# A change to a kernel

A Trainium2 kernel in raw Bass for eight cores. Each change is traced through the code before it is run; then its result is given, and at the end why.

## The inputs

From the reference program:

~~~python
kernel_name = 'mk_seq_preln_d1_jaxref_1024_e91f5b'
~~~

The reference program's inputs, by name, type and shape, before any split over the cores:

~~~text
L0_attn_x: float32 [8, 2048, 1024]
L0_attn_time_decay: float32 [1024]
L0_attn_time_first: float32 [1024]
L0_attn_time_mix_k: float32 [1, 1, 1024]
L0_attn_time_mix_v: float32 [1, 1, 1024]
L0_attn_time_mix_r: float32 [1, 1, 1024]
L0_attn_W_key: float32 [1024, 1024]
L0_attn_W_value: float32 [1024, 1024]
L0_attn_W_receptance: float32 [1024, 1024]
L0_attn_W_output: float32 [1024, 1024]
L0_ffn_router_w: float32 [1024, 16]
L0_ffn_router_bias: float32 [16]
L0_ffn_expert_gate_w: float32 [15, 1024, 512]
L0_ffn_expert_up_w: float32 [15, 1024, 512]
L0_ffn_expert_down_w: float32 [15, 512, 1024]
L0_ffn_conv_w: float32 [512, 1024, 3]
L0_ffn_shared_up_w: float32 [1024, 512]
L0_ffn_shared_down_w: float32 [512, 1024]
~~~

## The kernel

This version passes the check below. Parts that the changes do not touch are left out, as marked.

~~~python
import numpy as np
import concourse.bass as bass
import concourse.mybir as mybir
from concourse.bass_utils import run_bass_kernel_spmd
from contextlib import ExitStack
F32 = mybir.dt.float32
BF16 = mybir.dt.bfloat16
I32 = mybir.dt.int32
U32 = mybir.dt.uint32
AF = mybir.ActivationFunctionType
OP = mybir.AluOpType
AX = mybir.AxisListType
B, T, C = 8, 2048, 1024
CC = 8
NT = T // 128
NCH = 4
NU = NCH * CC
NE = 15
I = 512
ICC = 4
EPS = 1e-5
CAP = 320
NS = NE * CAP
PASSES = -(-T // CAP)
TOKTILES = [(o, min(128, CAP - o)) for o in range(0, CAP, 128)]
NTT = len(TOKTILES)
NCOL = NE * NTT
NTAB = 128 * NCOL
# ... lines 29 to 35 stand in the diff
    def __call__(self, inst, key=None):
        inst.then_inc(self.sem, 1)
        self.v += 1
        if key is not None:
# ... lines 40 to 46 stand in the diff
           ("g", s(1, 0)), ("wo", 15), ("ln2", 14), ("T2", 13), ("u", s(1, 0)),
           ("g", s(1, 1)), ("ln2", 15), ("T2", 14), ("u", s(1, 1)), ("sd", 0),
           ("g", s(1, 2)), ("T2", 15), ("sd", 1), ("u", s(1, 2)), ("lg", 3),
# ... lines 50 to 57 left out
        for ic in range(ICC):
# ... lines 59 to 65 left out
def build_one(ms, rec):
    nc = bass.Bass("TRN2", target_bir_lowering=False)
    def MS(key):
        return 1 if rec else ms[key]
# ... lines 70 to 72 left out
    wqkv_d = dram("wqkv", [CC, 128, 3 * C])
    wo_d = dram("wo", [128, CC * C])
# ... lines 75 to 80 left out
    cw_d = dram("cw", [ICC, 128, 24 * 128])
    su_d = dram("su", [128, ICC * C])
    sd_d = dram("sd", [128, ICC * C])
    rw_d = dram("rw", [128, CC * 16])
    wb_d = dram("wb_d", [len(CASTED), 128, 3 * 4096], BF16, "Internal")
    ln2_d = dram("ln2_d", [T + CAP, C], BF16, "Internal")
    l2T_d = dram("l2T_d", [NCH, 128, CC * 528], BF16, "Internal")
# ... lines 88 to 90 left out
    out_d = dram("out", [T + CAP, C], F32, "ExternalOutput")
    BASE = 16512
    pos = [BASE]
    def place(name, shape, dt, off=None):
        n = int(np.prod(shape[1:])) * (2 if dt == BF16 else 4)
        if off is None:
            off = pos[0]
            pos[0] += -(-n // 32) * 32
        return nc.alloc_sbuf_tensor_at(name, shape, dt, offset=off), off
    wqkv, o_a = place("wqkv", [128, CC, 3, CC, 128], BF16)
    mix0, o_m0 = place("mix0", [128, 3, CC, 512], BF16)
    mix1, o_m1 = place("mix1", [128, 3, CC, 512], BF16)
    mix = [mix0, mix1]
    wo, o_b = place("wo_sb", [128, CC, C], BF16)
    lnT, o_lt = place("lnT", [128, CC, 528], BF16)
    ln2T, o_l2 = place("ln2T", [128, CC, 528], BF16)
    yT0, o_y0 = place("yT0", [128, CC, 512], BF16)
    yT1, o_y1 = place("yT1", [128, CC, 512], BF16)
    yT = [yT0, yT1]
    xr0, o_x = place("xr0", [128, C], F32)
    xr1, _ = place("xr1", [128, C], F32)
    xr = [xr0, xr1]
    ln1tok, _ = place("ln1tok", [128, C], BF16)
    x1r0, o_x1 = place("x1r0", [128, C], F32)
    x1r1, _ = place("x1r1", [128, C], F32)
    x1r = [x1r0, x1r1]
    ln2tok = [place(f"ln2tok{i}", [128, C], BF16)[0] for i in range(2)]
    PQ0, o_t = place("PQ0", [128, 2, 516], F32)
    PQ1, _ = place("PQ1", [128, 2, 516], F32)
    PQ = [PQ0, PQ1]
    EV = [place(f"EV{i}", [128, 2, 512], F32)[0] for i in range(2)]
    DN, _ = place("DN", [128, 2, 512], F32)
    par, _ = place("par_sb", [128, 40], F32)
    cst, _ = place("cst_sb", [128, 80], F32)
    tri, _ = place("tri_sb", [128, 384], BF16)
    rwS, _ = place("rw_sb", [128, CC, 16], BF16)
    ewt, _ = place("ewt", [128, CC], F32)
    eut, _ = place("eut", [128, CC], F32)
    epst, _ = place("epst", [128, 1], F32)
    car, _ = place("car", [128, CC, 2], F32)
# ... lines 131 to 133 left out
    lg, _ = place("lg", [128, 4, 16], F32)
    m8, _ = place("m8", [128, 4, 8], F32)
    i8, _ = place("i8", [128, 4, 8], U32)
    oh, _ = place("oh", [128, 4, 2, 16], F32)
    ohr, _ = place("ohr", [128, 4, 2, 16], F32)
    ohb, _ = place("ohb", [128, 4, 16], BF16)
    dl, _ = place("dl", [128, 4, 20], F32)
    cnt, _ = place("cnt", [128, 16], F32)
    ssum, _ = place("ssum", [128, 4], F32)
    okt, _ = place("okt", [128, NT, 2], F32)
    kpt, _ = place("kpt", [128, NT, 2], F32)
    slt, _ = place("slt", [128, NT, 2], F32)
    ef, _ = place("ef", [128, NT, 2], F32)
    rk, _ = place("rk", [128, NT, 2], F32)
    tks, _ = place("tks", [128, NT, 2, 2], F32)
    rowi, _ = place("rowi", [128, NT, 2], I32)
    w15, _ = place("w15", [128, NT], F32)
# ... lines 151 to 161 stand in the diff
    hS = [place(f"hS{j}", [128, ICC, 512], BF16, o_y0 + 4096 * j)[0] for j in range(2)]
    hE = [place(f"hE{j}", [128, ICC, CAP], BF16, o_y1 + 2560 * j)[0] for j in range(2)]
    tabS, _ = place("tabS", [128, NCOL, 2], F32, o_y1 + 5120)
# ... lines 165 to 170 stand in the diff
    fbl, _ = place("fbl", [128, C], BF16, o_m1 + 14336)
    fbx = [place(f"fbx{j}", [128, C], F32, o_a + 4096 * j)[0] for j in range(3)]
    fidx, _ = place("fidx", [128, 2, NT], I32, o_a + 12288)
    fidx1, _ = place("fidx1", [128, NT], I32, o_a + 12416)
    fwm, _ = place("fwm", [128, NT, 2], F32, o_a + 12480)
    fz, _ = place("fz", [128, C], F32, o_a + 16384)
# ... lines 177 to 181 left out
    TRI = tri[:, 0:128]
    ONES = tri[:, 128:256]
    EYE = tri[:, 256:384]
# ... lines 185 to 196 left out
    gn = {}
    for what, a in plan:
        if what == "g":
            gn[a] = len(gn)
    with ExitStack() as st:
        sem = lambda n: st.enter_context(nc.semaphore(n))
        ps = st.enter_context(nc.psum_tensor("ps", [128, 8, 512], F32))
        pt = [ps[:, 6 + j, :].bitcast(BF16).rearrange("p (k t) -> p k t", k=CC) for j in range(2)]
        s_pe, s_dv, s_sc, s_pl = sem("s_pe"), sem("s_dv"), sem("s_sc"), sem("s_pl")
        s_par, s_cst, s_tri, s_rw, s_tk = sem("s_par"), sem("s_cst"), sem("s_tri"), sem("s_rw"), sem("s_tk")
        s_w = [sem(f"s_w{d}") for d in range(CC)]
        s_wo = sem("s_wo")
        s_x = [sem(f"s_x{i}") for i in range(2)]
        s_x0 = [sem(f"s_x0{i}") for i in range(2)]
        s_x1l = [sem(f"s_x1l{i}") for i in range(2)]
        s_x1s = [sem(f"s_x1s{i}") for i in range(2)]
        s_l2s = [sem(f"s_l2s{i}") for i in range(2)]
        s_l2T = sem("s_l2T")
        s_cw = [sem(f"s_cw{i}") for i in range(ICC)]
        s_su, s_sd = sem("s_su"), sem("s_sd")
        s_wb = [sem(f"s_wb{i}") for i in range(len(CASTED))]
        s_ew = [[sem(f"s_ew{j}_{p}") for p in range(3)] for j in range(NW)]
        s_eb = [[sem(f"s_eb{j}_{p}") for p in range(3)] for j in range(NW)]
        s_ls = [sem(f"s_ls{i}") for i in range(2)]
# ... lines 221 to 227 stand in the diff
            return e * NTT + j
        def w_here(eng, e, p):
            nth = len([f for f in range(e % NW, e + 1, NW) if (f in CASTED) == (e in CASTED)])
            eng.wait_ge((s_eb if e in CASTED else s_ew)[e % NW][p], 16 * nth)
# ... lines 232 to 234 left out
        for what, a in plan:
            if what == "sd":
                acc_order.append(("sd", a))
# ... lines 238 to 248 stand in the diff
        blk = main.enter_context(nc.Block())
        @blk.tensor
        def _(t):
            def unit(n):
                s, d, p = n // CC, n % CC, n % 2
                for b, key in enumerate(("k", "v", "r")):
                    if s == 0 and b == 0:
                        t.wait_ge(s_w[d], 16)
# ... lines 257 to 265 left out
                    for kc in range(CC):
                        mm = t.matmul(ps[:, bank, :], wqkv[:, d, b, kc, :], mix[s % 2][:, b, kc, :],
                                      start=(kc == 0), stop=(kc == CC - 1))
                    PE(mm, f"{key}{n}")
            def turn1(g):
                t.wait_ge(s_sc, MS(f"s:ln1n{g}"))
                if g >= 1:
# ... lines 273 to 278 stand in the diff
            def turn2(g):
                c, i = g // 4, g % 4
# ... lines 281 to 321 stand in the diff
                n = gn[a]
                pg = 2 * (n % 2)
                if n == 0:
                    t.wait_ge(s_sc, MS("s:e31"))
                elif n == 1:
                    t.wait_ge(s_dv, MS("v:y30"))
                else:
                    t.wait_ge(s_sc, MS(f"s:si{n - 2}"))
                if kind == "S":
                    if q == 0:
                        t.wait_ge(s_cw[ic], 16)
                    if ic == 0 and q < S_LAST:
                        t.wait_ge(s_ls[q % 2], 16 * (q // 2 + 1))
                    for kk in range(3):
                        for kc in range(CC):
                            mm = t.matmul(ps[:, pg, :], cwS[ic][:, kk * CC + kc, :], lns(q)[:, kc, 14 + kk:526 + kk],
                                          start=(kk == 0 and kc == 0), stop=(kk == 2 and kc == CC - 1))
                else:
# ... lines 340 to 345 left out
                    for kc in range(CC):
                        mm = t.matmul(ps[:, pg, 0:CAP], w_gu(q, ic, 0)[:, kc, :], xgT[q % 2][:, kc, :],
                                      start=(kc == 0), stop=(kc == CC - 1))
                PE(mm, f"g{n}")
            def up(a):
# ... lines 351 to 360 left out
                for kc in range(CC):
                    if kind == "S":
                        mm = t.matmul(ps[:, pu, :], suS[:, ic, kc, :], lns(q)[:, kc, 16:528],
                                      start=(kc == 0), stop=(kc == CC - 1))
                    else:
                        mm = t.matmul(ps[:, pu, 0:CAP], w_gu(q, ic, 1)[:, kc, :], xgT[q % 2][:, kc, :],
                                      start=(kc == 0), stop=(kc == CC - 1))
                PE(mm, f"u{n}")
            def shared_down(g):
# ... lines 370 to 376 stand in the diff
                for h in range(2):
                    for kc in range(ICC):
                        mm = t.matmul(ps[:, 4 + h, :], hS[c % 2][:, kc, 128 * i:128 * (i + 1)],
                                      sdS[:, kc, 512 * h:512 * (h + 1)], start=(kc == 0), stop=(kc == ICC - 1))
                PE(mm, f"sd{g}")
            def turn_rows(e):
                t.wait_ge(s_xg[e % 2], 16 * NTT * (e // 2 + 1))
# ... lines 384 to 392 stand in the diff
                        t.wait_ge(s_dv, MS(f"v:xt{q - 2}"))
                    for kc in range(CC):
                        mm = t.transpose(pt[q % 2][:, kc, 0:w], xg[e % 2][0:w, j, 128 * kc:128 * (kc + 1)], EYE[0:w, 0:w])
                    PE(mm, f"T{q}")
            def down(e):
                w_here(t, e, 2)
                t.wait_ge(s_dv, MS(f"v:h{gn[(('E', e), ICC - 1)]}"))
                for j, (o, w) in enumerate(TOKTILES):
                    q = ytile(e, j)
                    for h in range(2):
# ... lines 403 to 408 left out
                        for kc in range(ICC):
                            mm = t.matmul(ps[0:w, 4 + h, :], hE[e % 2][:, kc, o:o + w],
# ... lines 411 to 415 left out
            for s in range(NCH):
                for d in range(CC):
# ... lines 418 to 432 stand in the diff
                if what == "g":
                    gate(a)
                elif what == "u":
                    up(a)
# ... lines 437 to 443 stand in the diff
                    ranks(a)
                elif what == "sd":
# ... lines 446 to 451 left out
        def _(v):
# ... lines 453 to 469 left out
            def diff(s):
                if s >= 2:
                    v.wait_ge(s_pe, MS(f"t:r{8 * (s - 1) - 1}"))
                v.wait_ge(s_dv, MS(f"v:l1t{4 * s + 3}"))
# ... lines 474 to 478 left out
            def mixadd(s, b):
                settle()
                DV(v.tensor_tensor(mix[s % 2][:, b], mix[s % 2][:, b], prev, OP.add), f"x{'kvr'[b]}{s}")
# ... lines 482 to 488 stand in the diff
                d, p = n % CC, n % 2
                decay = ewt[:, d:d + 1].broadcast_to([128, 512])
# ... lines 491 to 496 stand in the diff
                v.wait_ge(s_dv, MS(f"v:ev{n}"))
                DV(v.tensor_tensor_scan(PQ[p][:, 0, 1:513], decay, EV[p][:, 0, :], car[:, d, 0:1], OP.mult, OP.add), f"P{n}")
# ... lines 499 to 504 left out
                    v.wait_ge(s_dv, MS(f"v:y{n - 1}"))
                DV(v.scalar_tensor_tensor(DN[:], EV[p][:], eut[:, d:d + 1], PQ[p][:, :, 0:512], OP.mult, OP.add), f"dn{n}")
# ... lines 507 to 523 stand in the diff
                    DV(v.max(m8[:, i, :], lg[:, i, :]))
                settle()
                for i in range(4):
                    DV(v.max_index(i8[:, i, :], m8[:, i, :], lg[:, i, :]))
                if c >= 1:
                    v.wait_ge(s_sc, MS(f"s:rex{c - 1}"))
# ... lines 530 to 538 left out
                DV(v.tensor_tensor(ohb[:], oh[:, :, 0, :], oh[:, :, 1, :], OP.add), f"oh{c}")
            def place_rows(c):
# ... lines 541 to 550 stand in the diff
                DV(v.tensor_reduce(ssum[:], dl[:, :, 0:16], AX.X, OP.add))
                v.wait_ge(s_dv, DV.v - 1)
# ... lines 553 to 579 left out
            def hmul(a):
                (kind, q), ic = a
                n = gn[a]
                v.wait_ge(s_sc, MS(f"s:si{n}"))
                v.wait_ge(s_pe, MS(f"t:u{n}"))
# ... lines 585 to 602 stand in the diff
                    q = ytile(e, j)
                    if q % 2 == 1:
                        v.wait_ge(s_pe, MS(f"t:T{q}"))
                        DV(v.tensor_copy(xgT[e % 2][:, :, o:o + w], pt[1][:, :, 0:w]), f"xt{q}")
            def yout(e):
                for j, (o, w) in enumerate(TOKTILES):
                    q = ytile(e, j)
# ... lines 610 to 616 stand in the diff
            DV(v.memset(lnT[:, :, 15:16], 0.0))
            DV(v.memset(ln2T[:, :, 0:16], 0.0), "halo")
# ... lines 619 to 629 left out
                mixmul(0, b)
                mixadd(0, b)
# ... lines 632 to 644 stand in the diff
                        if d == 3:
# ... lines 646 to 651 left out
                        if d == 6:
                            mixadd(s + 1, 1)
# ... lines 654 to 665 stand in the diff
                    place_rows(a)
                    if a == S_LAST:
# ... lines 668 to 686 left out
        def _(s_):
# ... lines 688 to 699 left out
            def first1(g):
# ... lines 701 to 706 left out
                s_.wait_ge(s_sc, SC.v)
                SC(s_.activation(scr[:, 5:6], scr[:, 1:2], AF.Copy, scale=scr[:, 4:5]))
            def stat1(g):
                s_.wait_ge(s_x[g % 2], 16 * ((g - 4) // 2 + 2))
                s_.wait_ge(s_pe, MS(f"t:T1_{g - 1}"))
                ln_stats(xr[g % 2][:], st1[g % 2], ln1tok[:])
            def norm1(g):
                s_.wait_ge(s_sc, SC.v)
                if g >= 1:
                    s_.wait_ge(s_pe, MS(f"t:T1_{g - 1}"))
# ... lines 717 to 723 stand in the diff
                    s_.wait_ge(s_pe, MS(f"t:T2_{g - 2}"))
                    s_.wait_ge(s_l2s[g % 2], 16 * (g // 2))
                ln_stats(x1r[g % 2][:], st2[g % 2], ln2tok[g % 2][:])
            def norm2(g):
                s_.wait_ge(s_sc, SC.v)
                SC(s_.activation(ln2tok[g % 2][:], x1r[g % 2][:], AF.Identity, scale=st2[g % 2][:, 4:5],
                                 bias=st2[g % 2][:, 5:6]), f"ln2n{g}")
            def land2(g):
                c, i = g // 4, g % 4
                if i == 0 and c >= 1:
                    s_.wait_ge(s_l2T, 16 * c)
                    s_.wait_ge(s_pe, MS(f"t:lg{c - 1}"))
                    s_.wait_ge(s_sc, SC.v)
                    SC(s_.activation(ln2T[:, :, 14:16], ln2T[:, :, 526:528], AF.Copy))
                if g == 0:
# ... lines 739 to 744 stand in the diff
                s_.wait_ge(s_pe, MS(f"t:k{n}"))
                SC(s_.activation(EV[n % 2][:, 1, :], ps[:, 0, :], AF.Exp), f"e{n}")
# ... lines 747 to 749 left out
            def rec_(n):
                s_.wait_ge(s_dv, MS(f"v:D{n}"))
                SC(s_.activation(ps[:, 2 + n % 2, :], ps[:, 2 + n % 2, :], AF.Ln))
                s_.wait_ge(s_sc, SC.v)
                SC(s_.activation(ps[:, 2 + n % 2, :], ps[:, 2 + n % 2, :], AF.Exp, scale=-1.0), f"rec{n}")
            def rex(c):
                s_.wait_ge(s_dv, MS(f"v:dl{c}"))
                SC(s_.activation(dl[:, :, 0:17], dl[:, :, 0:17], AF.Exp), f"rex{c}")
# ... lines 758 to 766 left out
            def land_rows(e):
                for j, (o, w) in enumerate(TOKTILES):
                    q = ytile(e, j)
                    if q % 2 == 0:
                        s_.wait_ge(s_pe, MS(f"t:T{q}"))
                        SC(s_.activation(xgT[e % 2][:, :, o:o + w], pt[0][:, :, 0:w], AF.Copy), f"xt{q}")
            def yout(e):
                for j, (o, w) in enumerate(TOKTILES):
                    q = ytile(e, j)
# ... lines 776 to 782 stand in the diff
                norm1(g)
            s_.wait_ge(s_par, 16)
            SC(s_.activation(ewt[:], par[:, 8:16], AF.Exp))
            s_.wait_ge(s_sc, SC.v)
# ... lines 787 to 790 left out
            for s in range(NCH):
                for d in range(CC):
                    n = CC * s + d
                    a, b = 4 * (s + 1), 4 * (s - 1)
# ... lines 795 to 826 stand in the diff
                    if a == 0:
                        for i in range(2):
                            s_.wait_ge(s_x1s[i], 16 * 8)
                            s_.wait_ge(s_l2s[i], 16 * 8)
# ... lines 831 to 835 left out
        def _(g_):
            pieces = [(k, p) for k in range(len(CASTED)) for p in range(3)]
# ... lines 838 to 841 left out
            def carry(n):
# ... lines 843 to 845 left out
                if CC <= n + 2 < NU:
                    g_.wait_ge(s_pl, MS(f"p:co{n + 2 - CC}"))
                    PL(g_.tensor_copy(PQ[p][:, :, 0:1], car[:, (n + 2) % CC, :].unsqueeze(2)), f"ci{n + 2}")
            def table(c):
                g_.wait_ge(s_dv, MS(f"v:rows{c}"))
                if c == 0:
                    g_.wait_ge(s_t0, 16)
# ... lines 853 to 856 left out
            def expert_w(e):
# ... lines 858 to 866 stand in the diff
                    else:
                        g_.wait_ge(s_pe, MS(f"t:d{ytile(e - NW, NTT - 1)}_1"))
                    g_.dma_start(wt[e % NW][:, 4096 * p:4096 * (p + 1)], ew_d[e][:, 4096 * p:4096 * (p + 1)]
                                 ).then_inc(s_ew[e % NW][p], 16)
# ... lines 871 to 877 stand in the diff
                    g_.wait_ge(s_pe, MS(f"t:T{ytile(e - 2, NTT - 1)}"))
                for j, (o, w) in enumerate(TOKTILES):
                    q = ytile(e, j)
                    g_.indirect_dma_start(xg[e % 2][0:w, j, :], None, ln2_d[:],
                                          bass.IndirectOffsetOnAxis(ap=idxS[0:w, q:q + 1], axis=0)
                                          ).then_inc(s_xg[e % 2], 16)
            def shared_add(g):
                n = acc_no("sd", g)
                if g == 0:
# ... lines 887 to 893 stand in the diff
                    q = ytile(e, j)
                    n = acc_no("dn", q)
# ... lines 896 to 929 stand in the diff
                    table(a)
                elif what == "sd":
                    shared_add(a)
                    if a == 5:
                        rows_in(0)
                        rows_in(1)
# ... lines 936 to 945 stand in the diff
        @blk.sync
        def _(sy):
            def ld_x(g):
                if g in (2, 3):
                    sy.dma_start(x1r[g - 2][:], x_d[128 * g:128 * (g + 1), :]).then_inc(s_x0[g - 2], 16)
                    return
                if g >= 4:
                    sy.wait_ge(s_sc, MS(f"s:ln1n{g - 2 if g >= 6 else g - 4}"))
                sy.dma_start(xr[g % 2][:], x_d[128 * g:128 * (g + 1), :]).then_inc(s_x[g % 2], 16)
            def ld_x1(g):
                if g < 2:
                    sy.wait_ge(s_sc, MS(f"s:ln1n{g + 2}"))
                else:
                    sy.wait_ge(s_x1s[g % 2], 16 * (g // 2))
# ... lines 960 to 973 stand in the diff
                    sy.wait_ge(s_dv, MS("v:xr3"))
                elif q == 1:
                    sy.wait_ge(s_sc, MS("s:ln1n15"))
                    sy.wait_ge(s_pe, MS("t:T1_15"))
                else:
                    sy.wait_ge(s_pe, MS(f"t:u{gn[(('S', q - 2), ICC - 1)]}"))
                sy.dma_start(lnS[q % 2][:].rearrange("p k t -> p (k t)"), l2T_d[q]).then_inc(s_ls[q % 2], 16)
            def ld_l2r(g):
# ... lines 982 to 988 stand in the diff
                    return
# ... lines 990 to 997 stand in the diff
                        sy.wait_ge(s_pe, MS(f"t:d{ytile(e - NW, NTT - 1)}_1"))
                    sy.dma_start(wt[e % NW][:, 4096 * p:4096 * (p + 1)],
                                 wb_d[CASTED.index(e)][:, 4096 * p:4096 * (p + 1)]).then_inc(s_eb[e % NW][p], 16)
            for g in range(4):
                ld_x(g)
            sy.dma_start(par[:], par_d[:]).then_inc(s_par, 16)
            sy.dma_start(cst[:], cst_d[:]).then_inc(s_cst, 16)
            sy.dma_start(tks[:].rearrange("p a b c -> p (a b c)"), tk_d[:]).then_inc(s_tk, 16)
# ... lines 1006 to 1009 left out
            sy.wait_ge(s_dv, MS("v:zero"))
            for o, w in TOKTILES:
# ... lines 1012 to 1048 stand in the diff
            ld_l2r(0)
            ld_l2r(1)
            ld_l2r(2)
# ... lines 1052 to 1058 stand in the diff
                ld_l2r(g)
            for e in range(2, NE):
                expert_w(e)
        main.close()
        def landed(eng, s_dma, n):
            eng.wait_ge(s_dma, 16 * n)
            if s_dma is s_fg:
                eng.dma_reset(range(s_dma.num, s_dma.num + 1))
            eng.sem_clear(s_dma)
# ... lines 1068 to 1181 left out
    wqkv = np.stack([rows(f32("L0_attn_W_" + n).T).reshape(128, CC, CC, 128) for n in ("key", "value", "receptance")])
# ... lines 1183 to 1209 left out
~~~

## The check

Each version is built for the chip and then run in the instruction-level simulator with its race detector on. The run must end, and the outputs must be finite and agree with the reference within bounds. A version can fail by a data race, a semaphore race, a deadlock, NaN or inf, wrong values, a read of memory that it has not written, or a refusal by the build. The simulator fills memory that was never written with NaN and refuses most reads of bytes that still belong to an earlier tile. The race detector takes semaphore waits and drains, with what follows from them, as order. Queue order serves between TensorE's matmuls and transposes, except in the row-tile case below; on another engine it does not order a compute instruction's write after an earlier compute instruction's read, whatever the distance. It also counts as data races, when nothing orders them, two engines on one PSUM bank and 32-partition quadrant, reads included; two matmuls from different row tiles of one tiling mode into one bank and quadrant; and two Pool instructions in which different Q7 cores both read or both write the same 16 partitions, the cores being counted from each operand's start partition. A wait on an engine's compute instruction covers its earlier compute instructions. Most reads of SBUF or PSUM bytes last written under another tensor's name are refused, padding included.

## Change 1, to the kernel above

~~~diff
--- before.py
+++ after.py
@@ -29,7 +29,9 @@
 S_LAST = NCH - 1
 NW = 4
 CASTED = (2, 3, 5, 6, 8, 9, 11, 12, 14)
-CAST_UNITS = [n for n in range(3, NU) if n % 3 != 1]
+CAST_UNITS = range(6, 24)
+NY = 6
+WO_AT = {1: [(0, 0)], 2: [(0, 1)], 3: [(1, 0)], 4: [(1, 1)], 5: [(2, 0), (2, 1)], 6: [(3, 0)], 7: [(3, 1)]}
 class Done:
     def __init__(self, sem, ms, px):
         self.sem, self.ms, self.px, self.v = sem, ms, px, 0
@@ -40,7 +42,7 @@
             self.ms[self.px + ":" + key] = self.v
 def stages():
     s = lambda q, ic: (("S", q), ic)
-    out = [("g", s(0, 0)), ("T2", 11), ("u", s(0, 0)), ("lg", 2),
+    out = [("ln2", 11), ("g", s(0, 0)), ("T2", 11), ("u", s(0, 0)), ("lg", 2),
            ("g", s(0, 1)), ("wo", 12), ("u", s(0, 1)), ("rk", 2),
            ("g", s(0, 2)), ("wo", 13), ("ln2", 12), ("u", s(0, 2)),
            ("g", s(0, 3)), ("wo", 14), ("ln2", 13), ("T2", 12), ("u", s(0, 3)),
@@ -151,11 +153,11 @@
     flg, _ = place("flg", [128, 1], F32)
     flg_i, _ = place("flg_i", [128, 1], I32)
     assert pos[0] <= 212863, pos[0]
-    w_off = [o_m0, o_m1, o_a, o_a + 24576]
+    w_off = [o_a + 24576, o_m1, o_m0, o_a]
     wt = [place(f"wt{j}", [128, 3 * 4096], BF16, w_off[j])[0] for j in range(NW)]
-    cwS = [place(f"cwS{ic}", [128, 24, 128], BF16, o_a + 6144 * ic)[0] for ic in range(ICC)]
-    suS, _ = place("suS", [128, ICC, CC, 128], BF16, o_a + 6144 * 4)
-    sdS, _ = place("sdS", [128, ICC, C], BF16, o_a + 6144 * 6)
+    cwS = [place(f"cwS{ic}", [128, 24, 128], BF16, o_m0 + 6144 * ic)[0] for ic in range(ICC)]
+    suS, _ = place("suS", [128, ICC, CC, 128], BF16, o_a)
+    sdS, _ = place("sdS", [128, ICC, C], BF16, o_a + 8192)
     xg = [place(f"xg{j}", [128, NTT, C], BF16, o_b + 6144 * j)[0] for j in range(2)]
     l2r = [place(f"l2r{j}", [128, C], BF16, o_b + 12288 + 2048 * j)[0] for j in range(2)]
     lnS = [place("lnS0", [128, CC, 528], BF16, o_lt)[0], place("lnS1", [128, CC, 528], BF16, o_x)[0]]
@@ -165,6 +167,7 @@
     idxS, _ = place("idxS", [128, NCOL], I32, o_y1 + 5632)
     xgT = [place(f"xgT{j}", [128, CC, CAP], BF16, o_x1 + 5120 * j)[0] for j in range(2)]
     ysb = [place(f"ysb{j}", [128, C], F32, o_t + 4096 * j)[0] for j in range(4)]
+    ysb += [place(f"ysb{4 + j}", [128, C], F32, o_x + 4096 * j)[0] for j in range(2)]
     sg = [place(f"sg{j}", [128, 512], F32, o_t + 16384 + 2048 * j)[0] for j in range(2)]
     fbs, _ = place("fbs", [128, CAP], F32, o_m1)
     fby = [place(f"fby{j}", [128, C], F32, o_m1 + 2048 + 4096 * j)[0] for j in range(3)]
@@ -221,7 +224,7 @@
         s_l2r = [sem(f"s_l2r{i}") for i in range(2)]
         s_t0, s_tb, s_tab, s_z = sem("s_t0"), sem("s_tb"), sem("s_tab"), sem("s_z")
         s_xg = [sem(f"s_xg{i}") for i in range(2)]
-        s_acc = [sem(f"s_acc{i}") for i in range(4)]
+        s_acc = [sem(f"s_acc{i}") for i in range(NY)]
         s_fg, s_fs = sem("s_fg"), sem("s_fs")
         PE, DV, SC, PL = Done(s_pe, ms, "t"), Done(s_dv, ms, "v"), Done(s_sc, ms, "s"), Done(s_pl, ms, "p")
         def ytile(e, j):
@@ -238,11 +241,13 @@
             if what == "dn":
                 acc_order += [("dn", ytile(a, j)) for j in range(NTT)]
         def ring_free(eng, n):
-            if n >= 4:
-                eng.wait_ge(s_acc[n % 4], 16 * (n // 4))
+            if n >= NY:
+                eng.wait_ge(s_acc[n % NY], 16 * (n // NY))
+            elif n >= 4:
+                eng.wait_ge(s_pe, MS(f"t:u{gn[(('S', 1), ICC - 1)]}"))
         def acc_all(eng, n):
-            for r in range(4):
-                k = (n - r + 3) // 4
+            for r in range(NY):
+                k = (n - r + NY - 1) // NY
                 if k > 0:
                     eng.wait_ge(s_acc[r], 16 * k)
         main = ExitStack()
@@ -273,6 +278,8 @@
                     t.wait_ge(s_dv, MS(f"v:l1t{g - 1}"))
                 else:
                     t.wait_ge(s_tri, 16)
+                if g == 12:
+                    t.wait_ge(s_dv, MS("v:rkf0"))
                 for kc in range(CC):
                     mm = t.transpose(pt[0][:, kc, :], ln1tok[:, 128 * kc:128 * (kc + 1)], EYE)
                 PE(mm, f"T1_{g}")
@@ -281,41 +288,39 @@
                 t.wait_ge(s_sc, MS(f"s:ln2n{g}"))
                 if g >= 1:
                     t.wait_ge(s_sc, MS(f"s:l2t{g - 1}"))
-                if i == 0 and c >= 1:
-                    t.wait_ge(s_dv, MS(f"v:rkf{c - 1}"))
                 for kc in range(CC):
                     mm = t.transpose(pt[1][:, kc, :], ln2tok[g % 2][:, 128 * kc:128 * (kc + 1)], EYE)
                 PE(mm, f"T2_{g}")
-            def wo_tile(g):
+            def wo_half(g, h):
                 c, i = g // 4, g % 4
-                if g == 0:
+                if g == 0 and h == 0:
                     t.wait_ge(s_wo, 16)
-                if i == 0:
+                if i == 0 and h == 0:
                     t.wait_ge(s_dv, MS(f"v:y{8 * c + 7}"))
                 if g >= 1:
-                    t.wait_ge(s_dv, MS(f"v:x1_{g - 1}"))
-                for h in range(2):
-                    for kc in range(CC):
-                        mm = t.matmul(ps[:, 4 + h, :], yT[c % 2][:, kc, 128 * i:128 * (i + 1)],
-                                      wo[:, kc, 512 * h:512 * (h + 1)], start=(kc == 0), stop=(kc == CC - 1))
-                PE(mm, f"wo{g}")
+                    t.wait_ge(s_dv, MS(f"v:x1_{g - 1}_{h}"))
+                for kc in range(CC):
+                    mm = t.matmul(ps[:, 4 + h, :], yT[c % 2][:, kc, 128 * i:128 * (i + 1)],
+                                  wo[:, kc, 512 * h:512 * (h + 1)], start=(kc == 0), stop=(kc == CC - 1))
+                PE(mm, f"wo{g}_{h}")
             def logits(c):
                 if c == 0:
                     t.wait_ge(s_rw, 16)
                 t.wait_ge(s_sc, MS(f"s:l2t{4 * c + 3}"))
+                t.wait_ge(s_dv, MS(f"v:l1t{min(4 * c + 15, 15)}"))
                 for i in range(4):
                     for kc in range(CC):
-                        mm = t.matmul(ps[:, 7, 16 * i:16 * (i + 1)], ln2T[:, kc, 16 + 128 * i:144 + 128 * i],
+                        mm = t.matmul(ps[:, 6, 16 * i:16 * (i + 1)], ln2T[:, kc, 16 + 128 * i:144 + 128 * i],
                                       rwS[:, kc, :], start=(kc == 0), stop=(kc == CC - 1))
                 PE(mm, f"lg{c}")
             def ranks(c):
                 t.wait_ge(s_dv, MS(f"v:oh{c}"))
                 for i in range(4):
                     for j in range(i):
-                        t.matmul(ps[:, 7, 16 * i:16 * (i + 1)], ONES, ohb[:, j, :], start=(j == 0), stop=False)
-                    t.matmul(ps[:, 7, 16 * i:16 * (i + 1)], TRI, ohb[:, i, :], start=(i == 0), stop=True)
+                        t.matmul(ps[:, 6, 16 * i:16 * (i + 1)], ONES, ohb[:, j, :], start=(j == 0), stop=False)
+                    t.matmul(ps[:, 6, 16 * i:16 * (i + 1)], TRI, ohb[:, i, :], start=(i == 0), stop=True)
                 for j in range(4):
-                    mm = t.matmul(ps[:, 7, 64:80], ONES, ohb[:, j, :], start=(j == 0), stop=(j == 3))
+                    mm = t.matmul(ps[:, 6, 64:80], ONES, ohb[:, j, :], start=(j == 0), stop=(j == 3))
                 PE(mm, f"rk{c}")
             def gate(a):
                 (kind, q), ic = a
@@ -370,7 +375,7 @@
                 c, i = g // 4, g % 4
                 if g == 0:
                     t.wait_ge(s_sd, 16)
-                    t.wait_ge(s_dv, MS("v:x1_15"))
+                    t.wait_ge(s_dv, MS("v:x1_15_1"))
                 else:
                     t.wait_ge(s_dv, MS(f"v:so{g - 1}"))
                 t.wait_ge(s_dv, MS(f"v:h{gn[(('S', c), ICC - 1)]}"))
@@ -384,9 +389,9 @@
                 for j, (o, w) in enumerate(TOKTILES):
                     q = ytile(e, j)
                     if q == 0:
-                        t.wait_ge(s_dv, MS("v:l1t15"))
+                        t.wait_ge(s_dv, MS(f"v:rkf{S_LAST}"))
                     elif q == 1:
-                        t.wait_ge(s_dv, MS(f"v:rkf{S_LAST}"))
+                        t.wait_ge(s_sc, MS("s:l2t15"))
                     elif q % 2 == 0:
                         t.wait_ge(s_sc, MS(f"s:xt{q - 2}"))
                     else:
@@ -418,15 +423,16 @@
                     unit(CC * s + d)
                     if s < S_LAST and d < 4:
                         turn1(4 * (s + 1) + d)
+                    if s >= 1:
+                        for i, h in WO_AT.get(d, []):
+                            wo_half(4 * (s - 1) + i, h)
                     if s >= 2:
-                        if d == 0:
+                        if d == 2:
                             turn2(4 * (s - 2) + 3)
-                        if d == 1:
+                        if d == 4:
                             logits(s - 2)
-                        if d == 2:
+                        if d == 5:
                             ranks(s - 2)
-                    if s >= 1 and 2 <= d <= 5:
-                        wo_tile(4 * (s - 1) + d - 2)
                     if s >= 1 and 5 <= d <= 7:
                         turn2(4 * (s - 1) + d - 5)
             for what, a in plan:
@@ -437,7 +443,8 @@
                 elif what == "T2":
                     turn2(a)
                 elif what == "wo":
-                    wo_tile(a)
+                    wo_half(a, 0)
+                    wo_half(a, 1)
                 elif what == "lg":
                     logits(a)
                 elif what == "rk":
@@ -482,7 +489,7 @@
             def y(n):
                 s, d = n // CC, n % CC
                 if d == 0 and s >= 2:
-                    v.wait_ge(s_pe, MS(f"t:wo{4 * (s - 2) + 3}"))
+                    v.wait_ge(s_pe, MS(f"t:wo{4 * (s - 2) + 3}_1"))
                 v.wait_ge(s_sc, MS(f"s:rec{n}"))
                 DV(v.tensor_tensor(yT[s % 2][:, d, :], DN[:, 0, :], ps[:, 2 + n % 2, :], OP.mult), f"y{n}")
             def wkv(n):
@@ -491,6 +498,10 @@
                 v.wait_ge(s_sc, MS(f"s:e{n}"))
                 v.wait_ge(s_pe, MS(f"t:v{n}"))
                 DV(v.tensor_tensor(EV[p][:, 0, :], EV[p][:, 1, :], ps[:, 1, :], OP.mult), f"ev{n}")
+                if n > CC:
+                    s, e = (n - 1) // CC, (n - 1) % CC
+                    for i, h in WO_AT.get(e, []) if s >= 1 else []:
+                        x1add(4 * (s - 1) + i, h)
                 if n >= 2:
                     v.wait_ge(s_pl, MS(f"p:co{n - 2}"))
                 DV(v.tensor_tensor_scan(PQ[p][:, 1, 1:513], decay, EV[p][:, 1, :], car[:, d, 1:2], OP.mult, OP.add), f"Q{n}")
@@ -507,17 +518,17 @@
                 v.wait_ge(s_sc, MS(f"s:E{n}"))
                 v.wait_ge(s_dv, MS(f"v:dn{n}"))
                 DV(v.scalar_tensor_tensor(ps[:, 2 + p, :], ps[:, 2 + p, :], 1.0, DN[:, 1, :], OP.add, OP.mult), f"D{n}")
-            def x1add(g):
-                v.wait_ge(s_pe, MS(f"t:wo{g}"))
+            def x1add(g, h):
+                half = slice(512 * h, 512 * (h + 1))
+                v.wait_ge(s_pe, MS(f"t:wo{g}_{h}"))
                 v.wait_ge(s_x1l[g % 2], 16 * (g // 2 + 1))
-                DV(v.tensor_tensor(x1r[g % 2][:], x1r[g % 2][:], ps[:, 4:6, :].rearrange("p a b -> p (a b)"), OP.add),
-                   f"x1_{g}")
+                DV(v.tensor_tensor(x1r[g % 2][:, half], x1r[g % 2][:, half], ps[:, 4 + h, :], OP.add), f"x1_{g}_{h}")
             def top2(c):
                 gs = slice(4 * c, 4 * c + 4)
                 if c == 0:
                     v.wait_ge(s_cst, 16)
                 v.wait_ge(s_pe, MS(f"t:lg{c}"))
-                DV(v.tensor_tensor(lg[:], ps[:, 7, 0:64].rearrange("p (a b) -> p a b", a=4),
+                DV(v.tensor_tensor(lg[:], ps[:, 6, 0:64].rearrange("p (a b) -> p a b", a=4),
                                    RB.unsqueeze(1).broadcast_to([128, 4, 16]), OP.add), f"lgev{c}")
                 settle()
                 for i in range(4):
@@ -541,10 +552,10 @@
                 gs = slice(4 * c, 4 * c + 4)
                 v.wait_ge(s_pe, MS(f"t:rk{c}"))
                 settle()
-                DV(v.tensor_tensor(lg[:], ps[:, 7, 0:64].rearrange("p (a b) -> p a b", a=4),
+                DV(v.tensor_tensor(lg[:], ps[:, 6, 0:64].rearrange("p (a b) -> p a b", a=4),
                                    cnt[:].unsqueeze(1).broadcast_to([128, 4, 16]), OP.add))
                 settle()
-                DV(v.tensor_tensor(cnt[:], cnt[:], ps[:, 7, 64:80], OP.add), f"rkf{c}")
+                DV(v.tensor_tensor(cnt[:], cnt[:], ps[:, 6, 64:80], OP.add), f"rkf{c}")
                 for i in range(2):
                     DV(v.tensor_tensor(ohr[:, :, i, :], oh[:, :, i, :], lg[:], OP.mult))
                 v.wait_ge(s_sc, MS(f"s:rex{c}"))
@@ -585,18 +596,18 @@
                 pu = 2 * (n % 2) + 1
                 if kind == "S":
                     if ic == 0:
-                        v.wait_ge(s_pe, MS(f"t:sd{4 * (q - 2) + 3}" if q >= 2 else "t:wo11"))
+                        v.wait_ge(s_pe, MS(f"t:sd{4 * (q - 2) + 3}" if q >= 2 else "t:wo11_1"))
                     DV(v.tensor_tensor(hS[q % 2][:, ic, :], sg[n % 2][:], ps[:, pu, :], OP.mult), f"h{n}")
                 else:
                     if ic == 0:
-                        v.wait_ge(s_pe, MS(f"t:d{ytile(q - 2, NTT - 1)}_1" if q >= 2 else "t:wo15"))
+                        v.wait_ge(s_pe, MS(f"t:d{ytile(q - 2, NTT - 1)}_1" if q >= 2 else "t:wo15_1"))
                     DV(v.tensor_tensor(hE[q % 2][:, ic, :], sg[n % 2][:, 0:CAP], ps[:, pu, 0:CAP], OP.mult), f"h{n}")
             def shared_out(g):
                 n = acc_no("sd", g)
                 v.wait_ge(s_pe, MS(f"t:sd{g}"))
                 v.wait_ge(s_l2r[g % 2], 16 * (g // 2 + 1))
                 ring_free(v, n)
-                DV(v.scalar_tensor_tensor(ysb[n % 4][:], l2r[g % 2][:], w15[:, g:g + 1],
+                DV(v.scalar_tensor_tensor(ysb[n % NY][:], l2r[g % 2][:], w15[:, g:g + 1],
                                           ps[:, 4:6, :].rearrange("p a b -> p (a b)"), OP.mult, OP.add), f"so{g}")
             def land_rows(e):
                 for j, (o, w) in enumerate(TOKTILES):
@@ -610,7 +621,7 @@
                     n = acc_no("dn", q)
                     v.wait_ge(s_pe, MS(f"t:d{q}_1"))
                     ring_free(v, n)
-                    DV(v.tensor_scalar(ysb[n % 4][0:w, 512:1024], ps[0:w, 5, :], tabS[0:w, q, 1:2], None, OP.mult),
+                    DV(v.tensor_scalar(ysb[n % NY][0:w, 512:1024], ps[0:w, 5, :], tabS[0:w, q, 1:2], None, OP.mult),
                        f"yo{q}")
             DV(v.memset(epst[:], EPS), "eps")
             DV(v.memset(ln2tok[0][:], 0.0), "zero")
@@ -632,13 +643,11 @@
             v.wait_ge(s_sc, MS("s:eu"))
             for s in range(NCH):
                 for d in range(CC):
-                    if s >= 2 and d == 2:
+                    if s >= 2 and d == 5:
                         top2(s - 2)
-                    if s >= 2 and d == 3:
+                    if s >= 2 and d == 6:
                         place_rows(s - 2)
                     wkv(CC * s + d)
-                    if s >= 1 and 3 <= d <= 6:
-                        x1add(4 * (s - 1) + d - 3)
                     if s < S_LAST:
                         if d <= 3:
                             land1(4 * (s + 1) + d)
@@ -654,12 +663,14 @@
                             mixmul(s + 1, 2)
                         if d == 7:
                             mixadd(s + 1, 2)
+            x1add(11, 1)
             y(31)
             for what, a in plan:
                 if what == "u":
                     hmul(a)
                 elif what == "wo":
-                    x1add(a)
+                    x1add(a, 0)
+                    x1add(a, 1)
                 elif what == "lg":
                     top2(a)
                 elif what == "rk":
@@ -717,7 +728,7 @@
                 SC(s_.activation(ln1tok[:], xsrc(g)[:], AF.Identity, scale=st1[g % 2][:, 4:5], bias=st1[g % 2][:, 5:6]),
                    f"ln1n{g}")
             def stat2(g):
-                s_.wait_ge(s_dv, MS(f"v:x1_{g}"))
+                s_.wait_ge(s_dv, MS(f"v:x1_{g}_1"))
                 if g == 0:
                     s_.wait_ge(s_z, 16 * NTT)
                 if g >= 2:
@@ -739,6 +750,12 @@
                     s_.wait_ge(s_dv, MS("v:halo"))
                 s_.wait_ge(s_pe, MS(f"t:T2_{g}"))
                 SC(s_.activation(ln2T[:, :, 16 + 128 * i:144 + 128 * i], pt[1], AF.Copy), f"l2t{g}")
+            def st_ln2(g):
+                s_.wait_ge(s_sc, MS(f"s:ln2n{g}"))
+                s_.dma_start(ln2_d[128 * g:128 * (g + 1), :], ln2tok[g % 2][:]).then_inc(s_l2s[g % 2], 16)
+            def st_l2T(c):
+                s_.wait_ge(s_sc, MS(f"s:l2t{4 * c + 3}"))
+                s_.dma_start(l2T_d[c], ln2T[:].rearrange("p k t -> p (k t)")).then_inc(s_l2T, 16)
             def ex_k(n):
                 if n >= 2:
                     s_.wait_ge(s_dv, MS(f"v:dn{n - 2}"))
@@ -776,7 +793,7 @@
                     n = acc_no("dn", q)
                     s_.wait_ge(s_pe, MS(f"t:d{q}_0"))
                     ring_free(s_, n)
-                    SC(s_.activation(ysb[n % 4][0:w, 0:512], ps[0:w, 4, :], AF.Copy, scale=tabS[0:w, q, 1:2]), f"y{q}")
+                    SC(s_.activation(ysb[n % NY][0:w, 0:512], ps[0:w, 4, :], AF.Copy, scale=tabS[0:w, q, 1:2]), f"y{q}")
             s_.wait_ge(s_dv, MS("v:eps"))
             for g in range(4):
                 first1(g)
@@ -795,32 +812,45 @@
                     ex_k(n)
                     if s >= 1 and d in (6, 7):
                         land2(b + d - 6)
-                    if s >= 2 and d in (0, 1):
-                        land2(b - 4 + d + 2)
+                    if s >= 2 and d == 0:
+                        land2(b - 2)
+                    if s >= 2 and d == 3:
+                        land2(b - 1)
+                    if s >= 2 and d == 1:
+                        norm2(b - 1)
+                        st_ln2(b - 1)
                     if s < S_LAST and d <= 2:
                         stat1(a + 1 + d)
-                    if s >= 1 and 4 <= d <= 7:
-                        stat2(b + d - 4)
                     ex_r(n)
                     if s < S_LAST and d <= 2:
                         norm1(a + 1 + d)
-                    if s >= 1 and 4 <= d <= 7:
+                    if s >= 1 and 4 <= d <= 6:
+                        stat2(b + d - 4)
+                    if s >= 2 and d == 6:
+                        rex(s - 2)
+                    rec_(n)
+                    if s >= 1 and 4 <= d <= 6:
                         norm2(b + d - 4)
+                        st_ln2(b + d - 4)
+                    if s >= 2 and d == 4:
+                        st_l2T(s - 2)
+                    if s >= 2 and d == 0:
+                        stat2(b - 1)
                     if s + 2 < NCH and d == 7:
                         stat1(a + 4)
                         norm1(a + 4)
-                    if s >= 2 and d == 2:
-                        rex(s - 2)
-                    rec_(n)
             land2(10)
             for what, a in plan:
                 if what == "g":
                     silu(a)
                 elif what == "T2":
                     land2(a)
+                    if a == 11:
+                        st_l2T(2)
                 elif what == "ln2":
                     stat2(a)
                     norm2(a)
+                    st_ln2(a)
                 elif what == "lg":
                     rex(a)
                 elif what == "T":
@@ -858,9 +888,7 @@
                 if e in CASTED:
                     return
                 for p in range(3):
-                    if e == 0:
-                        g_.wait_ge(s_pe, MS("t:r23"))
-                    elif e == 1:
+                    if e <= 1:
                         g_.wait_ge(s_pe, MS("t:r31"))
                     elif p < 2:
                         g_.wait_ge(s_pe, MS(f"t:u{gn[(('E', e - NW), 2 * p + 1)]}"))
@@ -871,7 +899,7 @@
             def rows_in(e):
                 if e == 0:
                     g_.wait_ge(s_dv, MS("v:idx"))
-                    g_.wait_ge(s_pe, MS("t:wo15"))
+                    g_.wait_ge(s_pe, MS("t:wo15_1"))
                     for i in range(2):
                         g_.wait_ge(s_l2s[i], 16 * 8)
                 if e >= 2:
@@ -887,7 +915,7 @@
                     for i in range(2):
                         g_.wait_ge(s_x1s[i], 16 * 8)
                 g_.wait_ge(s_dv, MS(f"v:so{g}"))
-                g_.dma_start(out_d[128 * g:128 * (g + 1), :], ysb[n % 4][:], accum_op=OP.add).then_inc(s_acc[n % 4], 16)
+                g_.dma_start(out_d[128 * g:128 * (g + 1), :], ysb[n % NY][:], accum_op=OP.add).then_inc(s_acc[n % NY], 16)
             def rows_add(e):
                 acc_all(g_, acc_no("dn", ytile(e, 0)))
                 for j, (o, w) in enumerate(TOKTILES):
@@ -896,34 +924,40 @@
                     g_.wait_ge(s_sc, MS(f"s:y{q}"))
                     g_.wait_ge(s_dv, MS(f"v:yo{q}"))
                     g_.indirect_dma_start(out_d[:], bass.IndirectOffsetOnAxis(ap=idxS[0:w, q:q + 1], axis=0),
-                                          ysb[n % 4][0:w, :], None, compute_op=OP.add).then_inc(s_acc[n % 4], 16)
+                                          ysb[n % NY][0:w, :], None, compute_op=OP.add).then_inc(s_acc[n % NY], 16)
             g_.dma_start(tri[:], tri_d[:]).then_inc(s_tri, 16)
-            for d in range(CC):
+            for i in range(2):
+                g_.wait_ge(s_x[i], 16)
+                g_.wait_ge(s_x0[i], 16)
+            for d in range(3):
                 g_.dma_start(wqkv[:, d].rearrange("p b k o -> p (b k o)"), wqkv_d[d]).then_inc(s_w[d], 16)
             g_.dma_start(rwS[:].rearrange("p k o -> p (k o)"), rw_d[:]).then_inc(s_rw, 16)
-            g_.dma_start(wo[:].rearrange("p k o -> p (k o)"), wo_d[:]).then_inc(s_wo, 16)
             m = 0
             for n in range(NU):
                 s, d = n // CC, n % CC
-                if n in CAST_UNITS and m < len(pieces):
+                if n + 3 < CC:
+                    g_.wait_ge(s_pe, MS(f"t:k{n}"))
+                    g_.dma_start(wqkv[:, n + 3].rearrange("p b k o -> p (b k o)"), wqkv_d[n + 3]).then_inc(s_w[n + 3], 16)
+                if n == 5:
+                    g_.dma_start(wo[:].rearrange("p k o -> p (k o)"), wo_d[:]).then_inc(s_wo, 16)
+                if n in CAST_UNITS:
                     to_bf16(m)
                     m += 1
                 if n == 24:
-                    expert_w(0)
-                if 25 <= n <= 28:
-                    g_.wait_ge(s_pe, MS(f"t:r{n - 1}"))
-                    g_.dma_start(cwS[n - 25][:].rearrange("p k o -> p (k o)"), cw_d[n - 25]).then_inc(s_cw[n - 25], 16)
-                if n == 30:
-                    g_.wait_ge(s_pe, MS("t:r29"))
+                    g_.wait_ge(s_pe, MS("t:r23"))
+                    for ic in range(ICC):
+                        g_.dma_start(cwS[ic][:].rearrange("p k o -> p (k o)"), cw_d[ic]).then_inc(s_cw[ic], 16)
+                if n == 27:
+                    g_.wait_ge(s_pe, MS("t:r26"))
                     g_.dma_start(suS[:].rearrange("p i k o -> p (i k o)"), su_d[:]).then_inc(s_su, 16)
+                    g_.dma_start(sdS[:].rearrange("p k o -> p (k o)"), sd_d[:]).then_inc(s_sd, 16)
                 if n < NU - CC:
                     carry(n)
                 elif n < NU - 2:
                     carry(n)
-                if s >= 2 and d == 4:
+                if s >= 2 and d == 7:
                     table(s - 2)
-            g_.wait_ge(s_pe, MS("t:r31"))
-            g_.dma_start(sdS[:].rearrange("p k o -> p (k o)"), sd_d[:]).then_inc(s_sd, 16)
+            expert_w(0)
             expert_w(1)
             for what, a in plan:
                 if what == "rk":
@@ -936,10 +970,11 @@
                     if m < len(pieces):
                         to_bf16(m)
                         m += 1
+                elif what == "T":
+                    if a + 2 < NE:
+                        rows_in(a + 2)
                 elif what == "dn":
                     rows_add(a)
-                    if a + 2 < NE:
-                        rows_in(a + 2)
                     if a + NW < NE:
                         expert_w(a + NW)
             acc_all(g_, len(acc_order))
@@ -960,14 +995,8 @@
                     sy.wait_ge(s_sc, MS(f"s:ln2n{g - 2}"))
                 sy.dma_start(x1r[g % 2][:], x_d[128 * g:128 * (g + 1), :]).then_inc(s_x1l[g % 2], 16)
             def st_x1(g):
-                sy.wait_ge(s_dv, MS(f"v:x1_{g}"))
+                sy.wait_ge(s_dv, MS(f"v:x1_{g}_1"))
                 sy.dma_start(out_d[128 * g:128 * (g + 1), :], x1r[g % 2][:]).then_inc(s_x1s[g % 2], 16)
-            def st_ln2(g):
-                sy.wait_ge(s_sc, MS(f"s:ln2n{g}"))
-                sy.dma_start(ln2_d[128 * g:128 * (g + 1), :], ln2tok[g % 2][:]).then_inc(s_l2s[g % 2], 16)
-            def st_l2T(c):
-                sy.wait_ge(s_sc, MS(f"s:l2t{4 * c + 3}"))
-                sy.dma_start(l2T_d[c], ln2T[:].rearrange("p k t -> p (k t)")).then_inc(s_l2T, 16)
             def ld_ls(q):
                 sy.wait_ge(s_l2T, 16 * (q + 1))
                 if q == 0:
@@ -982,7 +1011,7 @@
                 if g >= 2:
                     sy.wait_ge(s_dv, MS(f"v:so{g - 2}"))
                 else:
-                    sy.wait_ge(s_pe, MS("t:wo15"))
+                    sy.wait_ge(s_pe, MS("t:wo15_1"))
                 sy.dma_start(l2r[g % 2][:], ln2_d[128 * g:128 * (g + 1), :]).then_inc(s_l2r[g % 2], 16)
             def expert_w(e):
                 if e not in CASTED:
@@ -990,8 +1019,9 @@
                 sy.wait_ge(s_wb[CASTED.index(e)], 16 * 3)
                 for p in range(3):
                     if e < NW:
-                        sy.wait_ge(s_pe, MS("t:sd15"))
                         sy.wait_ge(s_pe, MS(f"t:u{gn[(('S', S_LAST), ICC - 1)]}"))
+                        if e == 3:
+                            sy.wait_ge(s_pe, MS("t:sd15"))
                     elif p < 2:
                         sy.wait_ge(s_pe, MS(f"t:u{gn[(('E', e - NW), 2 * p + 1)]}"))
                     else:
@@ -1012,37 +1042,35 @@
                 sy.dma_start(ln2_d[T + o:T + o + w, :], ln2tok[0][0:w, :]).then_inc(s_z, 16)
             for s in range(NCH):
                 a, b = 4 * (s + 1), 4 * (s - 1)
-                if s >= 2:
-                    st_l2T(s - 2)
-                if s == S_LAST:
-                    ld_ls(0)
-                    ld_ls(1)
                 if s < S_LAST:
                     ld_x(a + 2)
+                if s == 1:
+                    ld_x1(b)
+                if s >= 2:
+                    st_x1(b - 1)
+                if s < S_LAST:
                     ld_x(a + 3)
                 if s >= 1:
-                    ld_x1(b)
                     ld_x1(b + 1)
                 if s + 2 < NCH:
                     ld_x(a + 4)
                     ld_x(a + 5)
+                if s == S_LAST:
+                    ld_ls(0)
                 if s >= 1:
                     st_x1(b)
-                    st_ln2(b)
                     ld_x1(b + 2)
                     st_x1(b + 1)
-                    st_ln2(b + 1)
                     ld_x1(b + 3)
                     st_x1(b + 2)
-                    st_ln2(b + 2)
-                    st_x1(b + 3)
-                    st_ln2(b + 3)
-            st_l2T(2)
+                    if s < S_LAST:
+                        ld_x1(b + 4)
+            ld_ls(1)
             ld_x1(12)
+            st_x1(11)
             ld_x1(13)
             for g in range(12, 16):
                 st_x1(g)
-                st_ln2(g)
                 if g < 14:
                     ld_x1(g + 2)
             ld_ls(2)
@@ -1052,7 +1080,7 @@
             ld_l2r(3)
             ld_l2r(4)
             sy.wait_ge(s_tb, 16 * 2 * NT)
-            sy.wait_ge(s_pe, MS("t:wo15"))
+            sy.wait_ge(s_pe, MS("t:wo15_1"))
             sy.dma_start(tabS[:].rearrange("p a c -> p (a c)"),
                          tab_d[0:NTAB, :].rearrange("(p a) c -> p (a c)", p=128)).then_inc(s_tab, 16)
             for g in range(5, NT):
~~~

### Trace

1. Hunks in order.
 - Constants: `CAST_UNITS = range(6, 24)`, `NY = 6`, `WO_AT`. `stages()` gains `("ln2", 11)`.
 - SBUF: `wt` offsets move; `cwS` goes to o_m0, `suS`/`sdS` to o_a; `ysb` gains two slots at o_x. `s_acc` grows to NY, and `ring_free`/`acc_all` follow.
 - TensorE: `turn1(12)` waits rkf0. `wo_tile` splits into `wo_half` on bank 4+h. Logits and ranks move from bank 7 to bank 6. The unit loop is rescheduled.
 - VectorE: `x1add(g, h)` moves inside `wkv`; `top2` and `place_rows` move to d == 5 and d == 6.
 - ScalarE: `st_ln2` and `st_l2T` arrive here; `land2`, `stat2`, `norm2`, `rex` and `rec_` are reordered.
 - Pool: weight loads are staged, and `rows_in(a + 2)` moves to the "T" step.
 - Sync: the loads and stores are reordered.

2. Do the new SBUF places overlap live data? `wqkv` is 8·3·8·128·2 = 49152 bytes, 6144 per d. `cwS` fills 4·6144 = 24576 bytes, exactly mix0. Its loads wait `t:r23`, the last reader of mix0 at s = 2; s = 3 uses mix1. `suS` plus `sdS` cover o_a to o_a+16384, inside d = 0..2 (18432 bytes). They wait `t:r26`, the unit with s = 3, d = 2, so those blocks have had their last read. `wt0` covers d 4..7 and waits r31. `wt2` lies over `cwS` and waits u(S3, 3), which follows the last gate. `wt3` lies over `suS`/`sdS` and waits also for sd15. These close.

3. ysb4 and ysb5 lie at o_x, o_x+4096, inside lnS1 (8448 bytes). lnS1 serves q = 1 only, since q = 3 is S_LAST. `ring_free` for n = 4, 5 waits `t:u` of (S,1) with ic = 3, which is after the last read of lnS1. Closed for lnS1.

4. Staged `wqkv` loads: Pool loads d = 0..2, and at n = 0..4 waits `t:k{n}` and loads d = n+3. Could `carry(n)` hold back a load that unit n needs? At n = 2 blocks 0..5 are already issued before `carry(2)`, so the loads are three units ahead. `wo` is issued at n = 5 and first needed at s = 1, d = 1. `wait_ge(s_x[i], 16)` cannot be met by the second load of that slot: `ld_x(4)` is issued only after `s:ln1n0`, which reads what the first load brought (`first1` has lines left out). `CAST_UNITS` issues 18 pieces, leaving 9 of 27 for the sixteen "sd" steps.

5. The wo halves at s = 1, b = 0. TensorE: after unit 9, wo0_0, waiting y7; after unit 10, wo0_1; unit 11, wo1_0; unit 12, wo1_1; unit 13, wo2_0 and wo2_1; unit 14, wo3_0; unit 15, wo3_1. VectorE runs `x1add` in `wkv(n)` for e = (n−1) % 8. So x1_0_0 is in wkv(10), x1_0_1 in wkv(11), x1_1_0 in wkv(12), x1_1_1 in wkv(13), x1_2_0 and x1_2_1 in wkv(14), x1_3_0 in wkv(15), and x1_3_1 in wkv(16). The last of the `WO_AT` halves, x1_11_1, is the explicit `x1add(11, 1)` after the loop. wo2_1 waits x1_1_1, in wkv(13) after ev13, and TensorE has already issued unit 13. No loop between TensorE and VectorE appears here.

6. ScalarE against that at s = 1: `stat2(0)` at d = 4 waits x1_0_1 (wkv(11)); `stat2(1)` at d = 5 waits x1_1_1 (wkv(13), after ev13, which needs only `ex_k(13)` already issued); `stat2(2)` at d = 6 waits x1_2_1 in wkv(14), after ev14. All precede `rec_(n)`, but `x1add` stands before the parts of `wkv` that follow ev. At s = 1 there is no `rex`, so this pass closes.

7. Now s = 2, d = 6, so n = 22, b = 4, c = 0. The ScalarE lines in order: `ex_k(n)`, `land2(b + d - 6)`, `ex_r(n)`, then `if s >= 1 and 4 <= d <= 6: stat2(b + d - 4)`, then `if s >= 2 and d == 6: rex(s - 2)`, then `rec_(n)`. So `stat2(6)` stands before `rex(0)`. It begins `s_.wait_ge(s_dv, MS(f"v:x1_{g}_1"))`, that is x1_6_1.

8. Who makes x1_6_1? In `wkv(n)`, g = 4(s−1)+i with s taken from n−1. g = 6 has i = 2, s = 2, and (2, 1) sits in `WO_AT[5]`, so n−1 = 21 and n = 22. Only wkv(22) issues `x1add(6, 1)`.

9. What stands before wkv(22) on VectorE? The loop reads `if s >= 2 and d == 6: place_rows(s - 2)` and then `wkv(CC * s + d)`. So `place_rows(0)` comes first. Inside it, after the `ohr` products, is `v.wait_ge(s_sc, MS(f"s:rex{c}"))`, that is rex0.

10. Could rex0 be signalled earlier on ScalarE? `rex` is called in the loop only at d == 6 and in the plan for "lg", where `a` is 2 or 3. c = 0 therefore comes only from the s = 2, d = 6 line. `s_sc` counts ScalarE instructions, each incrementing once as it completes, and the Trainium skill's PSUM page calls the ScalarE and VectorE queues strict FIFO. A semaphore wait of `stat2(6)` standing ahead of `rex(0)` in the stream therefore holds it. The recorded tick of rex0 is larger than anything `s_sc` reaches before it.

11. Is there a way out through the waiting value of x1_6_1? Its tick in `s_dv` is counted in VectorE's program order, after the DV instructions of `place_rows(0)` that follow the rex wait. So `s_dv` stops below it. ScalarE waits for VectorE to pass wkv(22); VectorE waits in `place_rows(0)` for ScalarE to issue `rex(0)`. The cycle closes with no DMA or timing in it.

12. Was this pairing ordered before? The old text had `top2` at d == 2, `place_rows` at d == 3 and `rex` at d == 2. The `stat2` calls at d = 4..7 came later, so `rex` preceded the matching `stat2`. Only the new order puts the wait ahead.

13. Other places, briefly: bank 6 now holds logits and ranks, and `logits(c)` waits the `l1t` reader of that bank; `turn1(12)` waits rkf0. For s = 3, d = 6, `stat2(10)` and `rex(1)` repeat the same cycle, but the run does not get there.

14. Forecast: the cycle of step 11 is met on every schedule at unit 22, in the middle of the attention phase, before any expert work. The SBUF moves and the weight loads looked sound where printed. A race reported earlier in units 0 to 21 is possible through lines left out, but none was found. The run is expected to stop with ScalarE and VectorE each waiting on the other.

Verdict before the run: it deadlocks (chance of passing: 4 in 100).

### Result

The version deadlocked.

~~~text
DeadlockException: Deadlock detected!
simulate(): machine quiescent with 5 timeline(s) still parked — deadlock:
  Core 0: ACT waits for PE, PE waits for DVE, DVE waits for ACT.
  The program has branches, so an instruction said to be still to come may never run.
  Core 0: ACT is stuck at I-6518 (EventSemaphore, just before kernel.py:700): s_pe (Sem100) is 74 and must be >= 75. PE I-846 (Matmult, kernel.py:284) would add 1, but comes 8 instructions after I-838, where PE is stuck; 396 more instructions would add to it.
  Core 0: PE is stuck at I-838 (EventSemaphore, just before kernel.py:284): s_dv (Sem101) is 226 and must be >= 301. DVE I-5034 (TensorScalarPtr, kernel.py:520) would add 1, but comes 2 instructions after I-5032, where DVE is stuck; 458 more instructions would add to it.
  Core 0: DVE is stuck at I-5032 (EventSemaphore, just before kernel.py:520): s_sc (Sem102) is 175 and must be >= 182. ACT I-6519 (Activation, kernel.py:700) would add 1, but comes 1 instruction after I-6518, where ACT is stuck; 338 more instructions would add to it.
  Core 0: SP is stuck at I-8149 (EventSemaphore, just before kernel.py:989): s_sc (Sem102) is 175 and must be >= 183. ACT I-6519 (Activation, kernel.py:700) would add 1, but comes 1 instruction after I-6518, where ACT is stuck; 338 more instructions would add to it.
  Core 0: PL is stuck at I-7495 (EventSemaphore, just before kernel.py:875): s_dv (Sem101) is 226 and must be >= 234. DVE I-5034 (TensorScalarPtr, kernel.py:520) would add 1, but comes 2 instructions after I-5032, where DVE is stuck; 458 more instructions would add to it.
~~~

## Trying a fix

The message shows PE before line 284, in `turn1`, with s_dv at 226 of 301. The new `if g == 12` wait on rkf0 is in force there, at unit 16. rkf0 comes from `place_rows(0)`, which waits `t:rk0`; TensorE issues `ranks(0)` only after unit 21, so PE waits on its own later work. ACT (s_pe 74 of 75) waits T1_12 in `stat1(13)`, and DVE (s_sc 175 of 182) waits E16 behind it. Bank 6 needs no such wait: T1_15 precedes `logits(0)`, which waits l1t15; for later logits, wo7_1 and wo11_1 wait x1_6_1 and x1_10_1, behind rkf0 and rkf1. Step 11's cycle is the same slip at units 22 and 30. A repair must drop the wait and signal rex before `stat2`.

~~~diff
--- before.py
+++ after.py
@@ -279,6 +279,4 @@
                 else:
                     t.wait_ge(s_tri, 16)
-                if g == 12:
-                    t.wait_ge(s_dv, MS("v:rkf0"))
                 for kc in range(CC):
                     mm = t.transpose(pt[0][:, kc, :], ln1tok[:, 128 * kc:128 * (kc + 1)], EYE)
@@ -825,8 +823,8 @@
                     if s < S_LAST and d <= 2:
                         norm1(a + 1 + d)
+                    if s >= 2 and d == 6:
+                        rex(s - 2)
                     if s >= 1 and 4 <= d <= 6:
                         stat2(b + d - 4)
-                    if s >= 2 and d == 6:
-                        rex(s - 2)
                     rec_(n)
                     if s >= 1 and 4 <= d <= 6:
~~~

T1_12 then follows its ln1n12 and l1t11, so `stat1(13)` and E16 can proceed. At units 22 and 30 `rex` needs only dl, likely written by `top2` one unit earlier; `place_rows` can then finish and yield the x1 half that `stat2` awaits. No instruction is added. The risk is a race or a cycle in left-out lines of the units after 16, which the stop at unit 16 hid; the printed orders all close. Chance of passing: 82 in 100.

The patched version passed the check.

The run confirms the two hunks together; neither was tested alone, and the patched version was not run on a chip. The patch cures the fault and gives up the added rkf0 wait alone. "must drop the wait and signal rex before `stat2`" is too strong: `place_rows` after `wkv` would break step 11's cycle too. For `logits(3)`, not named there, wo14_0 waits x1_13_0, behind rkf2. That `top2` writes dl is a guess at left-out lines.

## Why change 1 failed

TensorE meets its semaphore waits in stream order, so a wait whose count depends on its own later matmul, here through VectorE, is never met. Before the change, `turn2` waited rkf{c-1} for bank 7 at d = 5, after `ranks` at d = 2.

A chip would hang too: the wait can never be met on any schedule. The Trainium skill's page on debugging hangs lists unsatisfiable waits as a cause.

The trace in hindsight. The verdict of a deadlock was right, but by a wrong cause. The reported stop is in `turn1(12)`, which step 13 passed over with "`turn1(12)` waits rkf0" without asking who makes rkf0.

Step 14 is false: "the cycle of step 11 is met on every schedule at unit 22". TensorE already stops after unit 16. The last sentence of step 14 is false too: the message reports ACT waiting for PE, PE for DVE and DVE for ACT, not ScalarE and VectorE each waiting on the other.

Steps 7 to 11 describe a second cycle that the printed code supports, but no run reached it. The patched version does not have it, since `rex(s - 2)` now stands before `stat2`.

The failing run settles nothing about the new SBUF places; the patched version keeps them and passed the check.

To carry over. When a wait is added to an early instruction of one engine for a result of a chain that passes through that same engine, find every link of the chain that this engine issues; if any of them comes after the wait in its own stream, the wait can never be met.
